# A change to a kernel

A Trainium2 kernel in raw Bass. Each change is traced through the code before it is run; then its result is given, and at the end why.

## The inputs

The reference program's inputs, by name, type and shape:

~~~text
x: float32 [16, 512, 128]
adj: float32 [16, 512, 512]
L0_gnn_W_q: float32 [128, 128]
L0_gnn_W_k: float32 [128, 128]
L0_gnn_W_v: float32 [128, 128]
L0_gnn_W_e: float32 [8, 1]
L0_gnn_W_o: float32 [128, 128]
L1_gnn_fc_w: float32 [128, 1024]
L1_gnn_fc_b: float32 [1024]
L1_gnn_q_w: float32 [128, 1]
L1_gnn_q_b: float32 [1]
L1_gnn_k_w: float32 [128, 1]
L1_gnn_k_b: float32 [1]
L1_gnn_fp_w: float32 [1024, 128]
L1_gnn_fp_b: float32 [128]
~~~

## The kernel

This version passes the check below. Parts that the changes do not touch are left out, as marked.

~~~python
import concourse.bass as bass
from concourse import mybir
from contextlib import ExitStack
def gnn_kernel(nc, x, adj, W_q, W_k, W_v, W_e, W_o, fc_w, fc_b, q_w, q_b, k_w, k_b, fp_w, fp_b, out):
    fp32 = mybir.dt.float32
    bf16 = mybir.dt.bfloat16
    i32 = mybir.dt.int32
    ALU = mybir.AluOpType
    ACT = mybir.ActivationFunctionType
    AX_X = mybir.AxisListType.X
    B, N, D = x.shape
    H = W_e.shape[0]
    HD = D // H
    P = 128
    NT = N // P
    HG = P // 32
    G = H // HG
    NEG = -1000000000.0
# ... lines 19 to 22 left out
    with ctx:
        def sb(name, shape, dt=fp32):
            return ctx.enter_context(nc.sbuf_tensor(name, shape, dt))
        def sem(name):
            return ctx.enter_context(nc.semaphore(name))
        HALF = 2 * H
        PARTS = ((0, 0), (0, 1), (1, 0), (1, 1), (0, 2), (2, 0))
        KR = HD * len(PARTS)
# ... lines 31 to 37 stand in the diff
        wkT = sb("wkT", [P, P])
        wvT = sb("wvT", [P, P])
# ... lines 40 to 47 left out
        wf = sb("wf", [P, D])
        bf = sb("bf", [P, D])
        qw = sb("qw", [P, D])
        kw = sb("kw", [P, D])
        qkcol = sb("qkcol", [P, 2])
        qkb = sb("qkb", [P, 2])
# ... lines 54 to 61 stand in the diff
        nrm = sb("nrm", [P, 2 * H])
        nab = sb("nab", [P, 2 * H])
# ... lines 64 to 66 left out
        X = sb("X", [P, NT, D])
        XR = sb("XR", [P, NT, D])
        A = [sb(f"A{i}", [P, NT, N]) for i in range(2)]
        AT = [sb(f"AT{i}", [P, 2, NT, N]) for i in range(2)]
# ... lines 71 to 74 left out
        V = [sb(f"V{i}", [P, NT, H, 32]) for i in range(2)]
        TE = [sb(f"TE{i}", [P, 2, N]) for i in range(4)]
        XT = sb("XT", [P, N])
        MX = [sb(f"MX{i}", [P, NT, 8]) for i in range(2)]
        OH = sb("OH", [P, NT, N], bf16)
        PT = [sb(f"PT{i}", [P, NT, N], bf16) for i in range(2)]
        OS = sb("OS", [P, G, N])
        RD = [sb(f"RD{i}", [P, G, NT, HG]) for i in range(2)]
        ON = sb("ON", [P, NT, H, HD])
        ONT = sb("ONT", [P, N])
        Y = sb("Y", [P, NT, D])
        ST = sb("ST", [P, NT, 6])
        MV = sb("MV", [P, 2, NT, 2])
# ... lines 88 to 90 left out
        X1 = sb("X1", [P, NT, D])
        CS = sb("CS", [P, 3, NT, D], bf16)
        CR = sb("CR", [P, NT, D])
        XB = sb("XB", [P, NT, D])
        XH = sb("XH", [P, NT, D])
        GT = sb("GT", [P, N])
        Z = sb("Z", [P, NT, D])
# ... lines 98 to 105 stand in the diff
        prod = AT[1][:, 1, 0:2, :].rearrange("p t n -> p (t n)").rearrange("p (h d) -> p h d", h=H)
        gx = X
        gadj = A[0]
# ... lines 109 to 141 left out
        bank = [ctx.enter_context(nc.psum_tensor(f"bank{i}", [P, 512], fp32)) for i in range(8)]
        S_BANK, O_BANK, M_BANK = bank[0:4], bank[4:6], bank[6:8]
        s_w = sem("s_w")
        s_c = sem("s_c")
# ... lines 146 to 153 left out
        s_bad = sem("s_bad")
        s_cnt_ps = sem("s_cnt_ps")
        s_cnt = sem("s_cnt")
        s_ord_ps = sem("s_ord_ps")
        s_flags = sem("s_flags")
# ... lines 159 to 163 left out
        out_st = sem("out_st")
        p_full = sem("p_full")
        p_act = sem("p_act")
        p_dve = sem("p_dve")
# ... lines 168 to 175 left out
        m_act = sem("m_act")
        recip = sem("recip")
# ... lines 178 to 183 stand in the diff
        t_mv = sem("t_mv")
        t_rs = sem("t_rs")
        t_x1 = sem("t_x1")
# ... lines 187 to 193 stand in the diff
        g_proj_ps = sem("g_proj_ps")
        g_proj = sem("g_proj")
# ... lines 196 to 227 left out
        def general_sync(sp):
            with sp.Fori(0, B) as b:
                needed, k = turn(sp, b)
                f = k + 1
                with sp.If(needed > 0):
                    sp.dma_start(gx[:], x[bass.ds(b, 1)].rearrange("o (t p) d -> p (o t) d", p=P)).then_inc(g_in, 16)
                    sp.dma_start(gadj[:], adj[bass.ds(b, 1)].rearrange("o (t p) n -> p (o t) n", p=P)).then_inc(g_in, 16)
                    sp.wait_ge(g_y, f)
                    sp.dma_start(out[bass.ds(b, 1)].rearrange("o (t p) d -> p (o t) d", p=P), gy[:]).then_inc(g_out, 16)
        def general_scalar(act):
            with act.Fori(0, B) as b:
                needed, k = turn(act, b)
                f = k + 1
                with act.If(needed > 0):
                    for layer in (0, 1):
                        with act.Fori(0, NT) as it:
                            t = k * NT + it
                            for h in range(H):
                                r = t * H + h
                                act.wait_ge(g_max[layer], r + 1)
                                nc.scalar.activation(gp[:], gt2[:], ACT.Exp, bias=gmax[:, 0:1],
                                                     accum_out=gsum[:, 0:1]).then_inc(g_exp[layer], 1)
                            if layer:
                                act.wait_ge(g_z, t + 1)
                                nc.scalar.activation(gln[:], gz[:], ACT.Tanh, scale=0.5).then_inc(g_sig, 1)
# ... lines 253 to 265 left out
        def general_gpsimd(pool):
            with pool.Fori(0, B) as b:
                needed, k = turn(pool, b)
                f = k + 1
                with pool.If(needed > 0):
                    for layer in (0, 1):
                        pool.wait_ge(g_var[layer], f)
                        nc.gpsimd.tensor_tensor(grstd[:], gvar[:], mhalf[:, 0:NT], ALU.pow).then_inc(g_rstd[layer], 1)
        def general_vector(dve):
            flat = lambda m: m[:].rearrange("p t n -> p (t n)")
# ... lines 276 to 375 left out
        def general_tensor(pe):
            with pe.Fori(0, B) as b:
                needed, k = turn(pe, b)
                f = k + 1
                with pe.If(needed > 0):
# ... lines 381 to 391 left out
                    with pe.Fori(0, NT) as it:
# ... lines 393 to 411 left out
                        mm(bank[4][:, 0:D], goT[:], woT[:]).then_inc(g_y_ps[0], 1)
# ... lines 413 to 425 left out
                    for h in range(H):
# ... lines 427 to 429 left out
                        mm(bank[3][:], ones[:], gdiag[:].rearrange("p t n -> p (t n)")).then_inc(g_krow_ps, 1)
# ... lines 431 to 448 left out
        class Graph:
            def __init__(self, base, off=0, eng=None, products=None):
                self.base, self.off, self.eng = base, off, eng
                self.static = isinstance(base, int)
                self.products = {} if products is None else products
            def up(self, k):
                return Graph(self.base, self.off + k, self.eng, self.products)
            def at(self, per, i, unit=1):
                if self.static:
                    return ((self.base + self.off) * per + i + 1) * unit
                if per * unit not in self.products:
                    self.products[per * unit] = self.eng.snap(self.base * (per * unit))
                return self.products[per * unit] + (self.off * per + i + 1) * unit
            @property
# ... lines 463 to 504 stand in the diff
        def mbank(name):
# ... lines 506 to 512 stand in the diff
                    pe.wait_ge(stack_in, m.at(12, 11, 16))
                for e in range(2):
# ... lines 515 to 518 left out
                    mm(S_BANK[c][:], QK[par][0:KR, 1, h, jt * P:(jt + 1) * P], QK[par][0:KR, 0, h, :]).then_inc(qk_ready, 1)
            def values(m, quad, par):
# ... lines 521 to 527 stand in the diff
                                            tile_position=(0, 32 * c))
# ... lines 529 to 537 stand in the diff
                if s == HALF - 1 and nxt:
                    scores(nx, 0, 1 - p)
                if bef and s == 1:
# ... lines 541 to 553 stand in the diff
                if s == 4 and nxt:
                    shared("q")
                    pe.wait_ge(p_act, nx.at(8, 0))
                    mm(mbank("q")[:], wqT[:], XT[:]).then_inc(p_full, 1)
                    shared("k")
                    mm(mbank("k")[:], wkT[:], XT[:]).then_inc(p_full, 1)
                if s == 5 and shared("onT", bef):
                    pe.wait_ge(normed, pv.at(2, 1))
                    for t in range(NT):
                        last = nc.tensor.transpose(mbank("onT")[:, t * P:(t + 1) * P],
                                                   ON[:, t, :, :].rearrange("p h d -> p (h d)"), ident[:])
                    last.then_inc(t_full, 1)
                if s == 6 and shared("v", nxt):
                    for t in range(NT):
# ... lines 568 to 574 stand in the diff
                def adjT(j):
                    if shared(f"a{j}", nxt):
                        pe.wait_ge(a_in, nx.at(1, 0, 16))
# ... lines 578 to 596 left out
                if s == 11:
                    if shared("t2g0", main):
                        pe.wait_ge(m_act, n.at(3, 0))
                        for t in range(NT):
                            last = nc.tensor.transpose(mbank("t2g0")[:, t * P:(t + 1) * P], OS[:, 0, t * P:(t + 1) * P],
                                                       ident[:])
                        last.then_inc(m_full, 1)
# ... lines 604 to 632 stand in the diff
                if s == 2 and bef:
                    take(8, pv_done, 7, pv, OS[:, 1, :], O_BANK[1][:], t_act)
                if s == 2 and nxt:
                    take(8, p_full, 0, nx, XT[:], mbank("xT")[:], p_act)
                if s == 4 and nxt:
                    if not (n.static and n.base + n.off == -1):
                        act.wait_ge(spl_out, n.at(1, 0, 16))
                    take(8, p_full, 1, nx, SPL[:, 0, 0, :], mbank("q")[:], p_act)
                    take(8, p_full, 2, nx, SPL[:, 1, 0, :], mbank("k")[:], p_act)
                if s == 6 and bef:
                    take(5, t_full, 1, pv, ONT[:], mbank("onT")[:], t_act)
# ... lines 644 to 653 stand in the diff
                    if s == when and nxt:
                        take(8, p_full, 4 + j, nx, AT[1 - p][:, 0, j, :], mbank(f"a{j}")[:], p_act)
                for k, when in enumerate((10, 12)):
                    if s == when and main:
# ... lines 658 to 668 stand in the diff
                h = g * HG + c
                if s == 0 and e == 0:
# ... lines 671 to 677 left out
                flat = AT[p][:].rearrange("p a t n -> p (a t n)")
                nc.vector.scalar_tensor_tensor(TE[s % 4][:, e, :], flat[:, bass.ds(signs[h] + jt * N, N)],
                                               we[:, h:h + 1], S_BANK[c][:], ALU.mult, ALU.add).then_inc(biased, 1)
            def side(s, part):
                if main and s < NT and part == 0:
                    nc.vector.max(MX[p][:, s, :], A[p][:, s, :]).then_inc(maxed, 1)
                if main and s < NT and part == 1:
                    dve.wait_ge(maxed, n.at(4, s))
                    if s == 0 and not (n.static and n.base + n.off == 0):
                        dve.wait_ge(m_full, n.up(-1).at(3, 2))
                    nc.vector.tensor_scalar(OH[:, s, :], A[p][:, s, :], MX[p][:, s, 0:1], None, ALU.is_ge).then_inc(onehot, 1)
                def norm(g, m, full, ev, per, name, rd):
                    o = mbank(name)[:].rearrange("p (t h c) -> p t h c", t=NT, h=HG)
                    if part == 0:
                        dve.wait_ge(full, m.at(per, ev))
# ... lines 693 to 705 stand in the diff
                    dve.wait_ge(p_act, nx.at(8, 1 + part))
                    nc.vector.tensor_tensor(RES[:, part, :], mbank("qk"[part])[:], SPL[:, part, 0, :],
                                            ALU.subtract).then_inc(p_dve, 1)
                if bef and (s, part) == (8, 0):
                    dve.wait_ge(t_full, pv.at(5, 2))
# ... lines 711 to 740 stand in the diff
                for part in range(2):
# ... lines 742 to 753 stand in the diff
                    pool.wait_ge(p_dve, nx.at(6, a))
                    alone(n)
                    G_.tensor_scalar(SPL[:, a, 1, :], RES[:, a, :], 1.0, 0.0, ALU.mult, ALU.add)
# ... lines 757 to 763 stand in the diff
                pool.drain()
                G_.tensor_tensor(RS[:, layer, :], VAR[:, layer, :], mhalf[:, 0:NT], ALU.pow)
                pool.drain()
                for t in range(NT):
                    last = G_.tensor_scalar(dst[:, t, :], src[:, t, :], NM[:, layer, t:t + 1], RS[:, layer, t:t + 1],
                                            ALU.add, ALU.mult)
                last.then_inc(done, 1)
            def masked(j):
                if nxt:
                    pool.wait_ge(p_dve, nx.at(6, 2 + j))
# ... lines 774 to 855 stand in the diff
                sp.dma_start(X[:], rows(x, nx)).then_inc(x_in, 16)
                if not first and not second:
# ... lines 858 to 865 stand in the diff
                sp.wait_ge(spl_out, parts_out)
                if not first and not second:
                    sp.wait_ge(qk_ready, scored)
                for r, parts in enumerate(PARTS):
                    for a in range(2):
                        sp.dma_start(QK[1 - p][HD * r:HD * r + HD, a, :, :],
                                     scratch[1 - p, :, a, parts[a], :].rearrange("(h d) i -> d h i", h=H)).then_inc(stack_in, 16)
        block = ctx.enter_context(nc.Block())
        @block.sync
        def _(sp):
            for dst, src in ((wq_rows, W_q), (wk_rows, W_k), (wv_rows, W_v), (wo_rows, W_o), (fcw[:], fc_w)):
                sp.dma_start(dst, src).then_inc(s_w, 16)
            sp.dma_start(we[:], W_e.rearrange("h o -> o h").to_broadcast([P, H])).then_inc(s_w, 16)
            sp.dma_start(fcb[:], fc_b.rearrange("(o n) -> o n", o=1)).then_inc(s_w, 16)
            sp.dma_start(fcb8[:], fc_b.rearrange("(h n) -> h n", h=H)).then_inc(s_w, 16)
            sp.dma_start(fpw[:], fp_w.rearrange("(h c) n -> c h n", h=H)).then_inc(s_w, 16)
            sp.dma_start(fpb[:], fp_b.rearrange("(o n) -> o n", o=1).to_broadcast([P, D])).then_inc(s_w, 16)
            sp.dma_start(qw[:], q_w.rearrange("n o -> o n").to_broadcast([P, D])).then_inc(s_w, 16)
            sp.dma_start(kw[:], k_w.rearrange("n o -> o n").to_broadcast([P, D])).then_inc(s_w, 16)
            sp.dma_start(qkcol[:, 0:1], q_w).then_inc(s_w, 16)
            sp.dma_start(qkcol[:, 1:2], k_w).then_inc(s_w, 16)
            sp.dma_start(qkb[:, 0:1], q_b.rearrange("(o n) -> o n", o=1).to_broadcast([P, 1])).then_inc(s_w, 16)
            sp.dma_start(qkb[:, 1:2], k_b.rearrange("(o n) -> o n", o=1).to_broadcast([P, 1])).then_inc(s_w, 16)
# ... lines 889 to 900 stand in the diff
            pool.affine_select(out=tri[:, 0:B], in_=tri[:, 0:B], compare_op=ALU.not_equal, fill=1.0, base=0,
# ... lines 902 to 907 stand in the diff
            for i in range(2):
                last = pool.memset(V[i][:], 1.0)
            last.then_inc(s_vones, 1)
            pool.wait_ge(s_norm, 1)
# ... lines 912 to 925 stand in the diff
            nc.vector.tensor_scalar(wqT[:], bank[0][:, 0:P], float(HD) ** -0.5, None, ALU.mult)
            nc.vector.tensor_copy(wkT[:], bank[0][:, P:2 * P])
# ... lines 928 to 951 left out
            nc.vector.tensor_copy(gst[:, 0:1], ones[:, 0:1]).then_inc(s_fold_in, 1)
# ... lines 953 to 957 left out
            nc.vector.tensor_copy(gst[:, 0:1], ones[:, 0:1]).then_inc(s_norm, 1)
# ... lines 959 to 979 left out
            nc.vector.tensor_scalar(weok[:], gst[:, 3:4], 1e-20, None, ALU.is_ge)
            nc.vector.tensor_copy(gst[:, 0:1], ones[:, 0:1]).then_inc(s_const, 1)
            dve.drain()
# ... lines 983 to 1001 stand in the diff
            for h in range(H):
                nc.tensor.transpose(bank[1 + h // 4][:, (h % 4) * P:(h % 4 + 1) * P], fcw[:, h * D:(h + 1) * D], ident[:])
            nc.tensor.transpose(bank[3][:, 0:H], fcb8[:], ident[0:H, 0:H]).then_inc(s_wT_ps, 1)
            pe.wait_ge(s_fold_in, 1)
            for h in range(H):
                mm(bank[4][:, 0:D], fcT[:, h, :], fpw[:, h, :], h == 0, h == H - 1)
            for h in range(H):
                mm(bank[5][:, 0:D], fcB[:, h, :], fpw[:, h, :], h == 0, h == H - 1)
# ... lines 1010 to 1021 stand in the diff
    import numpy as _np
# ... lines 1023 to 1035 left out
~~~

## The check

Each version is built for the chip and then run in the instruction-level simulator with its race detector on. The run must end, and the outputs must be finite and agree with the reference within bounds. A version can fail by a data race, a semaphore race, a deadlock, NaN or inf, wrong values, a read of memory that it has not written, or a refusal by the build. The simulator fills memory that was never written with NaN and refuses most reads of bytes that still belong to an earlier tile. The race detector takes semaphore waits and drains, with what follows from them, as order. Queue order serves between TensorE's matmuls and transposes, except in the row-tile case below; on another engine it does not order a compute instruction's write after an earlier compute instruction's read, whatever the distance. It also counts as data races, when nothing orders them, two engines on one PSUM bank and 32-partition quadrant, reads included; two matmuls from different row tiles of one tiling mode into one bank and quadrant; and two Pool instructions in which different Q7 cores both read or both write the same 16 partitions, the cores being counted from each operand's start partition. A wait on an engine's compute instruction covers its earlier compute instructions. Most reads of SBUF or PSUM bytes last written under another tensor's name are refused, padding included.

## Change 1, to the kernel above

~~~diff
--- before.py
+++ after.py
@@ -31,7 +31,7 @@
         ident = sb("ident", [P, P])
         identb = sb("identb", [P, P], bf16)
         ones = sb("ones", [P, P])
-        tri = sb("tri", [B, 2 * B])
+        tri = sb("tri", [B, 2 * B + 1])
         mhalf = sb("mhalf", [P, 2 * H])
         phalf = sb("phalf", [P, 2 * H])
         wqT = sb("wqT", [P, P])
@@ -54,8 +54,11 @@
         sgn = sb("sgn", [1, 2 * H], i32)
         gapmin = sb("gapmin", [P, 1])
         wesq = sb("wesq", [P, H])
+        fine = sb("fine", [P, B])
         checks = sb("checks", [P, B])
-        flags = sb("flags", [1, 2 * B], i32)
+        denoms = sb("denoms", [P, B, G * NT * HG])
+        tops = sb("tops", [P, B, NT, 2])
+        flags = sb("flags", [1, 2 * B + 1], i32)
         fcol = sb("fcol", [B, 1])
         weok = sb("weok", [P, 1])
         nsq = sb("nsq", [P, 4 * H])
@@ -98,8 +101,9 @@
         TH = sb("TH", [P, NT, D])
         U = sb("U", [P, NT, D])
         OUT = sb("OUT", [P, NT, D])
-        CK = sb("CK", [P, 4, 2 * NT])
-        CD = sb("CD", [P, 3, G * NT * HG])
+        CD = sb("CD", [P, 1])
+        CK = [A[0][:, t, 0:B * NT * 2].rearrange("p (b t k) -> p b t k", t=NT, k=2) for t in range(4)]
+        CR2 = A[1][:, 0, :].rearrange("p (b r) -> p b r", b=B)
         wq_rows, wk_rows, wv_rows, wo_rows = (A[1][:, 0, i * P:(i + 1) * P] for i in range(4))
         fcT = A[1][:, 1:3, :].rearrange("p t n -> p (t n)").rearrange("p (h d) -> p h d", h=H)
         fcB = AT[1][:, 0, 0:2, :].rearrange("p t n -> p (t n)").rearrange("p (h d) -> p h d", h=H)
@@ -178,6 +182,7 @@
         normed = sem("normed")
         t_full = sem("t_full")
         t_act = sem("t_act")
+        t_th = sem("t_th")
         t_y = sem("t_y")
         t_z = sem("t_z")
         t_u = sem("t_u")
@@ -187,7 +192,6 @@
         t_cs = sem("t_cs")
         t_xb = sem("t_xb")
         t_out = sem("t_out")
-        t_ck = sem("t_ck")
         g_in = sem("g_in")
         g_xT_ps = sem("g_xT_ps")
         g_xT = sem("g_xT")
@@ -463,42 +467,32 @@
             def index(self):
                 return bass.ds(self.base + self.off, 1)
         def bodies(eng, body):
-            body(Graph(0, -1), 1, True, False, False)
-            body(Graph(0), 0, True, True, False)
-            with eng.Fori(1, B - 2, 2) as n:
-                odd = Graph(n, 0, eng)
-                body(odd, 1, True, True, True)
-                body(odd.up(1), 0, True, True, True)
-            body(Graph(B - 1), 1, False, True, True)
-            body(Graph(B), 0, False, False, True)
+            def peeled(m):
+                body(Graph(m), m % 2, *(0 <= m + rel < B for rel in (1, 0, -1, -2)))
+            for m in (-1, 0, 1):
+                peeled(m)
+            with eng.Fori(2, B - 3, 2) as n:
+                even = Graph(n, 0, eng)
+                body(even, 0, True, True, True, True)
+                body(even.up(1), 1, True, True, True, True)
+            for m in range(B - 2, B + 2):
+                peeled(m)
         USES = (
-            ("xT", 0, p_act, 0, 8, 1), ("t2g1", 1, normed, 1, 2, -1), ("q", 0, p_dve, 0, 6, 1), ("k", 1, p_dve, 1, 6, 1),
-            ("onT", 0, t_act, 1, 4, -1), ("v", 1, p_act, 3, 8, 1), ("wo", 0, t_y, 0, 1, -1), ("a0", 1, p_act, 4, 8, 1),
-            ("a1", 0, p_act, 5, 8, 1), ("oh0", 1, m_act, 1, 3, 0), ("t2g0", 0, normed, 0, 2, 0), ("a2", 1, p_act, 6, 8, 1),
-            ("oh1", 0, m_act, 2, 3, 0), ("gather", 1, t_act, 2, 4, -1), ("a3", 0, p_act, 7, 8, 1), ("fold", 1, t_z, 0, 1, -1))
+            ("fold", 1, t_z, 0, 1, -2), ("xT", 0, p_act, 0, 8, 1), ("t2g1", 1, normed, 1, 2, -1), ("q", 0, p_dve, 0, 6, 1),
+            ("k", 1, p_dve, 1, 6, 1), ("onT", 0, t_act, 1, 3, -1), ("v", 1, p_act, 3, 8, 1), ("wo", 0, t_y, 0, 1, -1),
+            ("a0", 1, p_act, 4, 8, 1), ("a1", 0, p_act, 5, 8, 1), ("oh0", 1, m_act, 1, 3, 0), ("t2g0", 0, normed, 0, 2, 0),
+            ("a2", 1, p_act, 6, 8, 1), ("oh1", 0, m_act, 2, 3, 0), ("a3", 1, p_act, 7, 8, 1), ("gather", 0, t_act, 2, 3, -1))
         NAMES = [u[0] for u in USES]
-        def exists(rel, n, has_next, has_before, main):
-            return {1: has_next, 0: main, -1: has_before}[rel]
-        def bank_free(pe, name, n, has_next, main, has_before):
+        def bank_free(pe, name, n):
             i = NAMES.index(name)
-            flags_now = {1: has_next, 0: main, -1: has_before}
-            for back in range(i - 2, -1, -2):
-                _, _, s, ev, per, rel = USES[back]
-                if flags_now[rel]:
-                    pe.wait_ge(s, n.up(rel).at(per, ev))
-                    return
-            if n.static:
-                m = n.base + n.off - 1
-                flags_then = {1: -1 <= m < B - 1, 0: 0 <= m < B, -1: 1 <= m}
-                if m < -1:
-                    return
-            else:
-                flags_then = {1: True, 0: True, -1: False}
-            for back in range(len(USES) - 1 - ((len(USES) - 1 - i) % 2), -1, -2):
-                _, _, s, ev, per, rel = USES[back]
-                if flags_then[rel]:
-                    pe.wait_ge(s, n.up(rel - 1).at(per, ev))
-                    return
+            for turn_back in (0, 1):
+                first_back = i - 2 if turn_back == 0 else len(USES) - 1 - ((len(USES) - 1 - i) % 2)
+                for back in range(first_back, -1, -2):
+                    _, _, s, ev, per, rel = USES[back]
+                    m = n.up(rel - turn_back)
+                    if not m.static or 0 <= m.base + m.off < B:
+                        pe.wait_ge(s, m.at(per, ev))
+                        return
         def rows(src, m):
             src = src[m.index] if not m.static else src[m.base + m.off:m.base + m.off + 1]
             return src.rearrange("o (t p) d -> p (o t) d", p=P)
@@ -506,7 +500,7 @@
             return M_BANK[USES[NAMES.index(name)][1]]
         def mm(o, l, r, start=True, stop=True):
             return nc.tensor.matmul(o, l, r, start=start, stop=stop)
-        def fast_tensor(pe, n, p, nxt, main, bef):
+        def fast_tensor(pe, n, p, nxt, main, bef, bef2):
             def scores(m, s, par):
                 g, jt, hp = s // (2 * NT), (s // 2) % NT, s % 2
                 if s == 0:
@@ -521,7 +515,7 @@
                 g, jt = quad // NT, quad % NT
                 pe.wait_ge(exped, m.at(HALF, 2 * quad + 1))
                 if jt == 0 and not (m.static and m.base + m.off == 0):
-                    pe.wait_ge(*((m_act, m.up(-1).at(3, 0)) if g == 0 else (t_act, m.up(-1).at(4, 0))))
+                    pe.wait_ge(*((m_act, m.up(-1).at(3, 0)) if g == 0 else (t_act, m.up(-1).at(3, 0))))
                 for c in range(HG):
                     last = nc.tensor.matmul(O_BANK[g][32 * c:32 * c + 32, :], V[par][:, jt, g * HG + c, :],
                                             TE[(2 * quad + c // 2) % 4][:, c % 2, :], start=jt == 0, stop=jt == NT - 1,
@@ -529,9 +523,9 @@
                 last.then_inc(pv_done, 1)
             def shared(name, when=True):
                 if when:
-                    bank_free(pe, name, n, nxt, main, bef)
+                    bank_free(pe, name, n)
                 return when
-            nx, pv = n.up(1), n.up(-1)
+            nx, pv, pv2 = n.up(1), n.up(-1), n.up(-2)
             for s in range(HALF):
                 if main and s < HALF - 1:
                     scores(n, s + 1, p)
@@ -541,13 +535,18 @@
                     values(pv, 2 * NT - 1, 1 - p)
                 if main and s >= 3 and s % 2:
                     values(n, (s - 3) // 2, p)
+                if s == 1 and shared("fold", bef2):
+                    pe.wait_ge(t_act, pv2.at(3, 2))
+                    for t in range(NT):
+                        last = mm(mbank("fold")[:, t * P:(t + 1) * P], GT[:, t * P:(t + 1) * P], wf[:])
+                    last.then_inc(t_full, 1)
                 if s == 2 and shared("xT", nxt):
                     pe.wait_ge(x_in, nx.at(1, 0, 16))
                     for t in range(NT):
                         last = nc.tensor.transpose(mbank("xT")[:, t * P:(t + 1) * P], X[:, t, :], ident[:])
                     last.then_inc(p_full, 1)
                 if s == 3 and shared("t2g1", bef):
-                    pe.wait_ge(t_act, pv.at(4, 0))
+                    pe.wait_ge(t_act, pv.at(3, 0))
                     for t in range(NT):
                         last = nc.tensor.transpose(mbank("t2g1")[:, t * P:(t + 1) * P], OS[:, 1, t * P:(t + 1) * P], ident[:])
                     last.then_inc(t_full, 1)
@@ -568,7 +567,7 @@
                         last = mm(mbank("v")[:, t * P:(t + 1) * P], XT[:, t * P:(t + 1) * P], wvT[:])
                     last.then_inc(p_full, 1)
                 if s == 7 and shared("wo", bef):
-                    pe.wait_ge(t_act, pv.at(4, 1))
+                    pe.wait_ge(t_act, pv.at(3, 1))
                     for t in range(NT):
                         last = mm(mbank("wo")[:, t * P:(t + 1) * P], ONT[:, t * P:(t + 1) * P], woT[:])
                     last.then_inc(t_full, 1)
@@ -604,29 +603,30 @@
                     adjT(2)
                 if s == 12:
                     onehotT(1)
-                    if shared("gather", bef):
-                        pe.wait_ge(t_cs, pv.at(1, 0))
-                        pe.wait_ge(m_act, pv.at(3, 2))
-                        for k in range(3):
-                            for j in range(NT):
-                                last = mm(mbank("gather")[:], CS[:, k, j, :], PT[1 - p][:, j, :], k == 0 and j == 0,
-                                          k == 2 and j == NT - 1)
-                        last.then_inc(t_full, 1)
                 if s == 13:
                     adjT(3)
-                    if shared("fold", bef):
-                        pe.wait_ge(t_act, pv.at(4, 2))
-                        for t in range(NT):
-                            last = mm(mbank("fold")[:, t * P:(t + 1) * P], GT[:, t * P:(t + 1) * P], wf[:])
+                if s >= 13 and bef:
+                    k = s - 13
+                    if k == 0:
+                        shared("gather")
+                        pe.wait_ge(m_act, pv.at(3, 2))
+                    pe.wait_ge(t_cs, pv.at(3, k))
+                    for j in range(NT):
+                        last = mm(mbank("gather")[:], CS[:, k, j, :], PT[1 - p][:, j, :], k == 0 and j == 0,
+                                  k == 2 and j == NT - 1)
+                    if k == 2:
                         last.then_inc(t_full, 1)
-        def fast_scalar(act, n, p, nxt, main, bef):
-            nx, pv = n.up(1), n.up(-1)
+                if bef and not nxt and not main and s == 10:
+                    pe.wait_ge(s_bad, 1)
+                    mm(S_BANK[0][0:B, 0:1], checks[:], ones[:, 0:1]).then_inc(s_cnt_ps, 1)
+                    pe.wait_ge(s_cnt, 1)
+                    mm(S_BANK[1][0:1, 0:2 * B + 1], fcol[:], tri[:]).then_inc(s_ord_ps, 1)
+        def fast_scalar(act, n, p, nxt, main, bef, bef2):
+            nx, pv, pv2 = n.up(1), n.up(-1), n.up(-2)
             def take(per, sem_, ev, m, out_, in_, done):
                 act.wait_ge(sem_, m.at(per, ev))
                 nc.scalar.copy(out_, in_).then_inc(done, 1)
             for s in range(HALF):
-                if s == 13 and bef:
-                    take(5, t_full, 3, pv, GT[:], mbank("gather")[:], t_act)
                 if main:
                     act.wait_ge(biased, n.at(2 * HALF, 2 * s + 1))
                     nc.scalar.activation(TE[s % 4][:], TE[s % 4][:], ACT.Exp).then_inc(exped, 1)
@@ -644,10 +644,8 @@
                 if s == 7 and nxt:
                     act.wait_ge(p_full, nx.at(8, 3))
                     act.wait_ge(s_vones, 1)
-                    for t in range(NT):
-                        last = nc.scalar.copy(V[1 - p][:, t, :, 0:HD],
-                                              mbank("v")[:, t * P:(t + 1) * P].rearrange("p (h d) -> p h d", h=H))
-                    last.then_inc(p_act, 1)
+                    nc.scalar.copy(V[1 - p][:, :, :, 0:HD].rearrange("p t h d -> p (t h) d"),
+                                   mbank("v")[:].rearrange("p (h d) -> p h d", d=HD)).then_inc(p_act, 1)
                 if s == 10 and main:
                     take(8, pv_done, 3, n, OS[:, 0, :], O_BANK[0][:], m_act)
                 for j, when in enumerate((8, 9, 11, 13)):
@@ -658,11 +656,55 @@
                         act.wait_ge(m_full, n.at(3, 2 * k))
                         nc.scalar.copy(PT[p][:, 2 * k:2 * k + 2, :].rearrange("p t n -> p (t n)"),
                                        mbank(f"oh{k}")[:].bitcast(bf16)).then_inc(m_act, 1)
-                if s == 14 and bef:
-                    act.wait_ge(t_z, pv.at(1, 0))
-                    nc.scalar.activation(TH[:], Z[:], ACT.Tanh, scale=0.5).then_inc(t_act, 1)
-        def fast_vector(dve, n, p, nxt, main, bef):
-            nx, pv = n.up(1), n.up(-1)
+                if s == 3 and bef2:
+                    act.wait_ge(t_z, pv2.at(1, 0))
+                    nc.scalar.activation(TH[:], Z[:], ACT.Tanh, scale=0.5).then_inc(t_th, 1)
+                if s == 15 and bef:
+                    take(5, t_full, 3, pv, GT[:], mbank("gather")[:], t_act)
+        def which_need_general(dve):
+            m2, b2, l2, w2 = CK
+            dve.drain()
+            nc.vector.tensor_scalar(m2, tops[:], -1.0, 1.0, ALU.mult, ALU.add)
+            dve.drain()
+            nc.vector.tensor_scalar(b2, m2, NEG, None, ALU.mult)
+            dve.drain()
+            nc.vector.tensor_scalar(w2, b2, 0.0, None, ALU.max)
+            nc.vector.tensor_scalar(m2, b2, 0.0, None, ALU.min)
+            dve.drain()
+            nc.vector.tensor_scalar(l2, m2, 0.01, None, ALU.mult)
+            nc.vector.tensor_tensor(b2, w2, m2, ALU.subtract)
+            dve.drain()
+            nc.vector.tensor_tensor(l2, l2, w2, ALU.add)
+            nc.vector.tensor_tensor(b2[:, :, :, 0], b2[:, :, :, 0], b2[:, :, :, 1], ALU.add)
+            dve.drain()
+            nc.vector.tensor_tensor(l2[:, :, :, 0], l2[:, :, :, 0], l2[:, :, :, 1], ALU.subtract)
+            nc.vector.tensor_scalar(b2[:, :, :, 0], b2[:, :, :, 0], 2.0 ** -21, None, ALU.mult)
+            dve.drain()
+            nc.vector.tensor_scalar(b2[:, :, :, 0], b2[:, :, :, 0], gapmin[:, 0:1], None, ALU.add)
+            dve.drain()
+            nc.vector.tensor_tensor(w2[:, :, :, 0], l2[:, :, :, 0], b2[:, :, :, 0], ALU.is_ge)
+            nc.vector.tensor_scalar(CR2, denoms[:], 1e20, None, ALU.is_le)
+            dve.drain()
+            nc.vector.scalar_tensor_tensor(CR2, denoms[:], 1e-30, CR2, ALU.is_ge, ALU.mult)
+            nc.vector.tensor_reduce(checks[:], w2[:, :, :, 0], AX_X, ALU.min)
+            dve.drain()
+            nc.vector.tensor_reduce(fine[:], CR2, AX_X, ALU.min)
+            nc.vector.tensor_scalar(checks[:], checks[:], weok[:, 0:1], None, ALU.mult)
+            dve.drain()
+            nc.vector.tensor_tensor(checks[:], checks[:], fine[:], ALU.mult)
+            dve.drain()
+            nc.vector.tensor_scalar(checks[:], checks[:], -1.0, 1.0, ALU.mult, ALU.add).then_inc(s_bad, 1)
+            dve.wait_ge(s_cnt_ps, 1)
+            nc.vector.tensor_scalar(fcol[:], S_BANK[0][0:B, 0:1], 0.5, None, ALU.is_ge).then_inc(s_cnt, 1)
+            dve.wait_ge(s_ord_ps, 1)
+            nc.vector.tensor_copy(flags[:], S_BANK[1][0:1, 0:2 * B + 1]).then_inc(s_flags, 1)
+        def where_needed(eng, general):
+            eng.wait_ge(s_flags, 1)
+            how_many = eng.value_load(flags[0:1, 2 * B:2 * B + 1], min_val=0, max_val=B)
+            with eng.If(how_many > 0):
+                general(eng)
+        def fast_vector(dve, n, p, nxt, main, bef, bef2):
+            nx, pv, pv2 = n.up(1), n.up(-1), n.up(-2)
             def bias(s, e):
                 g, jt, hp = s // (2 * NT), (s // 2) % NT, s % 2
                 c = 2 * hp + e
@@ -693,13 +735,17 @@
                         nc.vector.reciprocal(rd[:, g, :, :], o[:, :, :, HD]).then_inc(recip, 1)
                     else:
                         dve.wait_ge(recip, m.at(2, g))
-                        for t in range(NT):
-                            last = nc.vector.tensor_tensor(
-                                ON[:, t, g * HG:(g + 1) * HG, :], o[:, t, :, 0:HD],
-                                rd[:, g, t, :].rearrange("p (h o) -> p h o", o=1).to_broadcast([P, HG, HD]), ALU.mult)
-                        last.then_inc(normed, 1)
+                        nc.vector.tensor_tensor(
+                            ON[:, :, g * HG:(g + 1) * HG, :], o[:, :, :, 0:HD],
+                            rd[:, g, :, :].rearrange("p t (h o) -> p t h o", o=1).to_broadcast([P, NT, HG, HD]),
+                            ALU.mult).then_inc(normed, 1)
                 if s == 4 and bef:
                     norm(1, pv, t_full, 0, 5, "t2g1", RD[1 - p])
+                if (s, part) == (5, 0) and bef:
+                    nc.vector.tensor_copy(denoms[:, pv.index, :].rearrange("p o r -> p (o r)"),
+                                          RD[1 - p][:].rearrange("p g t h -> p (g t h)"))
+                if (s, part) == (4, 0) and main:
+                    nc.vector.tensor_copy(tops[:, n.index, :, :].rearrange("p o t k -> p (o t) k"), MX[p][:, :, 0:2])
                 if s == 12 and main:
                     norm(0, n, m_full, 1, 3, "t2g0", RD[p])
                 if s == 5 and nxt:
@@ -711,30 +757,29 @@
                     dve.wait_ge(xr_in, pv.at(1, 0, 16))
                     nc.vector.tensor_tensor(Y[:].rearrange("p t d -> p (t d)"), mbank("wo")[:],
                                             XR[:].rearrange("p t d -> p (t d)"), ALU.add).then_inc(t_y, 1)
-                if bef and (s, part) in ((8, 1), (15, 1)):
-                    layer = int(s == 15)
-                    src = (Y, U)[layer]
-                    dve.wait_ge(*((t_y, pv.at(1, 0)) if layer == 0 else (t_u, pv.at(1, 0))))
-                    for t in range(NT):
-                        nc.vector.bn_stats(ST[:, t, :], src[:, t, :])
-                if bef and ((s, part) == (9, 0) or (s, part) == (15, 1)):
-                    layer = int(s == 15)
-                    dve.drain()
-                    for t in range(NT):
-                        last = nc.vector.bn_aggr(MV[:, layer, t, :], ST[:, t, :])
-                    last.then_inc(t_mv, 1)
+                for layer, src, m, made, stats_at, mean_at, when in (
+                        (0, Y, pv, t_y, (8, 1), (9, 0), bef), (1, U, pv2, t_u, (5, 1), (6, 1), bef2)):
+                    if when and (s, part) == stats_at:
+                        dve.wait_ge(made, m.at(1, 0))
+                        for t in range(NT):
+                            nc.vector.bn_stats(ST[:, t, :], src[:, t, :])
+                    if when and (s, part) == mean_at:
+                        dve.drain()
+                        for t in range(NT):
+                            last = nc.vector.bn_aggr(MV[:, layer, t, :], ST[:, t, :])
+                        last.then_inc(t_mv, 1)
                 for j, when in enumerate(((9, 1), (10, 1), (12, 0), (14, 1))):
                     if nxt and (s, part) == when:
                         dve.wait_ge(p_act, nx.at(8, 4 + j))
                         nc.vector.tensor_scalar(MT[:, j, :], AT[1 - p][:, 0, j, :], 0.0, -BIG, ALU.is_equal,
                                                 ALU.mult).then_inc(p_dve, 1)
-                if bef and (s, part) == (14, 0):
-                    dve.wait_ge(t_full, pv.at(5, 4))
-                    dve.wait_ge(t_xb, pv.at(1, 0))
+                if bef2 and (s, part) == (2, 1):
+                    dve.wait_ge(t_full, pv2.at(5, 4))
+                    dve.wait_ge(t_xb, pv2.at(1, 0))
                     nc.vector.tensor_tensor(Z[:].rearrange("p t d -> p (t d)"), mbank("fold")[:],
                                             XB[:].rearrange("p t d -> p (t d)"), ALU.add).then_inc(t_z, 1)
-                if bef and (s, part) == (15, 0):
-                    dve.wait_ge(t_act, pv.at(4, 3))
+                if bef2 and (s, part) == (5, 0):
+                    dve.wait_ge(t_th, pv2.at(1, 0))
                     nc.vector.scalar_tensor_tensor(U[:].rearrange("p t d -> p (t d)"), TH[:].rearrange("p t d -> p (t d)"), 0.5,
                                                    XH[:].rearrange("p t d -> p (t d)"), ALU.mult, ALU.add).then_inc(t_u, 1)
             for s in range(HALF):
@@ -742,12 +787,14 @@
                     if main:
                         bias(s, part)
                     side(s, part)
-        def fast_gpsimd(pool, n, p, nxt, main, bef):
-            nx, pv = n.up(1), n.up(-1)
+                    if bef and not nxt and not main and (s, part) == (9, 0):
+                        which_need_general(dve)
+        def fast_gpsimd(pool, n, p, nxt, main, bef, bef2):
+            nx, pv, pv2 = n.up(1), n.up(-1), n.up(-2)
             G_ = nc.gpsimd
             def alone(m):
                 if not m.static:
-                    G_.tensor_tensor(CD[:, 0, 0:1], mhalf[:, 0:1], mhalf[:, 0:1], ALU.mult)
+                    G_.tensor_tensor(CD[:], mhalf[:, 0:1], mhalf[:, 0:1], ALU.mult)
             flat = lambda m: m[:].rearrange("p t d -> p (t d)")
             if nxt:
                 for a in range(2):
@@ -757,7 +804,7 @@
                     pool.drain()
                     G_.tensor_tensor(SPL[:, a, 2, :], RES[:, a, :], SPL[:, a, 1, :], ALU.subtract).then_inc(p_pool, 1)
             def scale(layer, dst, src, done):
-                pool.wait_ge(t_mv, pv.at(2, layer))
+                pool.wait_ge(t_mv, (pv, pv2)[layer].at(2, layer))
                 alone(n)
                 G_.tensor_scalar(VAR[:, layer, :], MV[:, layer, :, 1], 1.0, EPS, ALU.mult, ALU.add)
                 G_.tensor_scalar(NM[:, layer, :], MV[:, layer, :, 0], -1.0, 0.0, ALU.mult, ALU.add)
@@ -774,82 +821,41 @@
                     G_.tensor_tensor(AT[1 - p][:, 1, j, :], AT[1 - p][:, 0, j, :], MT[:, j, :], ALU.subtract)
                     pool.drain()
                     G_.tensor_tensor(AT[1 - p][:, 0, j, :], AT[1 - p][:, 0, j, :], MT[:, j, :], ALU.add).then_inc(p_pool, 1)
-            if bef:
-                q = 1 - p
-                m2 = CK[:, 0, :].rearrange("p (t k) -> p t k", t=NT)
-                b2 = CK[:, 1, :].rearrange("p (t k) -> p t k", t=NT)
-                l2 = CK[:, 2, :].rearrange("p (t k) -> p t k", t=NT)
-                w2 = CK[:, 3, :].rearrange("p (t k) -> p t k", t=NT)
-                G_.tensor_scalar(m2, MX[q][:, :, 0:2], -1.0, 1.0, ALU.mult, ALU.add)
-                pool.drain()
-                G_.tensor_scalar(b2, m2, NEG, 0.0, ALU.mult, ALU.add)
-                pool.drain()
-                G_.tensor_scalar(w2, b2, 0.0, 0.0, ALU.max, ALU.add)
-                G_.tensor_scalar(m2, b2, 0.0, 0.0, ALU.min, ALU.add)
-                pool.drain()
-                G_.tensor_scalar(l2, m2, 0.01, 0.0, ALU.mult, ALU.add)
-                pool.wait_ge(recip, pv.at(2, 1))
-                G_.tensor_tensor(b2, w2, m2, ALU.subtract)
-                pool.drain()
-                G_.tensor_tensor(l2, l2, w2, ALU.add)
-                G_.tensor_tensor(b2[:, :, 0], b2[:, :, 0], b2[:, :, 1], ALU.add)
-                pool.drain()
-                G_.tensor_tensor(l2[:, :, 0], l2[:, :, 0], l2[:, :, 1], ALU.subtract)
-                G_.tensor_scalar(b2[:, :, 0], b2[:, :, 0], 2.0 ** -21, gapmin[:, 0:1], ALU.mult, ALU.add)
-                pool.drain()
-                G_.tensor_tensor(l2[:, :, 0], l2[:, :, 0], b2[:, :, 0], ALU.subtract)
-                pool.drain()
-                G_.tensor_scalar(w2[:, :, 0], l2[:, :, 0], 0.0, None, ALU.is_ge)
-                r = RD[q][:].rearrange("p g t h -> p (g t h)")
-                G_.tensor_scalar(CD[:, 0, :], r, 1e20, None, ALU.is_le)
-                G_.tensor_scalar(CD[:, 1, :], r, 1e-30, None, ALU.is_ge)
-                pool.drain()
-                G_.tensor_tensor(CD[:, 2, :], CD[:, 0, :], CD[:, 1, :], ALU.mult)
-                pool.drain()
-                for half_ in (16, 8, 4):
-                    G_.tensor_tensor(CD[:, 2, 0:half_], CD[:, 2, 0:half_], CD[:, 2, half_:2 * half_], ALU.mult)
-                    pool.drain()
-                G_.tensor_tensor(w2[:, :, 0], w2[:, :, 0], CD[:, 2, 0:NT], ALU.mult)
-                pool.drain()
-                G_.tensor_tensor(w2[:, 0:2, 0], w2[:, 0:2, 0], w2[:, 2:4, 0], ALU.mult)
-                pool.drain()
-                bcol = checks[:, pv.base + pv.off:pv.base + pv.off + 1] if pv.static else checks[:, bass.ds(pv.base + pv.off, 1)]
-                G_.tensor_tensor(bcol, w2[:, 0:1, 0], w2[:, 1:2, 0], ALU.mult).then_inc(t_ck, 1)
+            if bef2:
+                scale(1, OUT, U, t_out)
+                pool.wait_ge(t_out, pv2.at(1, 0))
+                pool.dma_start(rows(out, pv2), OUT[:]).then_inc(out_st, 16)
             if bef:
                 scale(0, X1, Y, t_x1)
                 pool.drain()
-                G_.tensor_scalar(flat(CS[:, 0]), flat(X1), 1.0, 0.0, ALU.mult, ALU.add)
+                G_.tensor_scalar(flat(CS[:, 0]), flat(X1), 1.0, 0.0, ALU.mult, ALU.add).then_inc(t_cs, 1)
                 pool.drain()
                 G_.tensor_tensor(flat(CR), flat(X1), flat(CS[:, 0]), ALU.subtract)
                 pool.drain()
-                G_.tensor_scalar(flat(CS[:, 1]), flat(CR), 1.0, 0.0, ALU.mult, ALU.add)
+                G_.tensor_scalar(flat(CS[:, 1]), flat(CR), 1.0, 0.0, ALU.mult, ALU.add).then_inc(t_cs, 1)
                 pool.drain()
                 G_.tensor_tensor(flat(CS[:, 2]), flat(CR), flat(CS[:, 1]), ALU.subtract).then_inc(t_cs, 1)
-                for t in range(NT):
-                    G_.tensor_tensor(XB[:, t, :], X1[:, t, :], bf[:], ALU.add)
+            masked(0)
+            if bef:
+                G_.tensor_tensor(XB[:], X1[:], bf[:].rearrange("p (o d) -> p o d", o=1).to_broadcast([P, NT, D]), ALU.add)
                 G_.tensor_scalar(flat(XH), flat(X1), 1.0, 0.5, ALU.mult, ALU.add).then_inc(t_xb, 1)
-            masked(0)
-            masked(1)
-            if bef:
-                scale(1, OUT, U, t_out)
-                pool.wait_ge(t_out, pv.at(1, 0))
-                pool.dma_start(rows(out, pv), OUT[:]).then_inc(out_st, 16)
-            masked(2)
-            masked(3)
-            if bef:
-                pool.wait_ge(out_st, pv.at(1, 0, 16))
-        def fast_sync(sp, n, p, nxt, main, bef):
-            nx, pv = n.up(1), n.up(-1)
+            for j in range(1, NT):
+                masked(j)
+            if bef2:
+                pool.wait_ge(out_st, pv2.at(1, 0, 16))
+        def fast_sync(sp, n, p, nxt, main, bef, bef2):
+            nx, pv, pv2 = n.up(1), n.up(-1), n.up(-2)
             first = n.static and n.base + n.off == -1
             second = n.static and n.base + n.off == 0
             at = lambda m, *a: m.at(*a) if m.static else sp.snap(m.at(*a))
+            pv_first = pv.static and pv.base + pv.off == 0
             if nxt:
                 x_free = at(n, 8, 0)
                 parts_made, parts_out = at(nx, 6, 1), at(nx, 1, 0, 16)
                 if not first and not second:
                     onehots, scored = at(n.up(-1), 4, 3), at(n, 2 * HALF, 0)
-            if bef:
-                y_made = at(pv, 1, 0)
+            if bef and not pv_first:
+                added = at(pv2, 1, 0)
             if nxt:
                 if not first:
                     sp.wait_ge(p_full, x_free)
@@ -858,8 +864,9 @@
                     sp.wait_ge(onehot, onehots)
                 sp.dma_start(A[1 - p][:], rows(adj, nx)).then_inc(a_in, 16)
             if bef:
+                if not pv_first:
+                    sp.wait_ge(t_y, added)
                 sp.dma_start(XR[:], rows(x, pv)).then_inc(xr_in, 16)
-                sp.wait_ge(t_y, y_made)
             if nxt:
                 sp.wait_ge(p_pool, parts_made)
                 sp.dma_start(scratch[1 - p], SPL[:]).then_inc(spl_out, 16)
@@ -889,12 +896,11 @@
             bodies(sp, lambda *a: fast_sync(sp, *a))
             last = Graph(B - 1)
             sp.wait_ge(out_st, last.at(1, 0, 16))
-            sp.wait_ge(s_flags, 1)
-            general_sync(sp)
+            where_needed(sp, general_sync)
         @block.gpsimd
         def _(pool):
             pool.memset(ident[:], 0.0).then_inc(s_c, 1)
-            pool.memset(tri[:], 0.0).then_inc(s_c, 1)
+            pool.memset(tri[:, 0:2 * B], 0.0).then_inc(s_c, 1)
             pool.wait_ge(s_c, 2)
             pool.affine_select(out=ident[:], in_=ident[:], compare_op=ALU.not_equal, fill=1.0, base=0,
                                pattern=[[-1, P]], channel_multiplier=1).then_inc(s_c, 1)
@@ -902,6 +908,7 @@
                                pattern=[[-1, B]], channel_multiplier=1).then_inc(s_c, 1)
             pool.affine_select(out=tri[:, B:2 * B], in_=tri[:, B:2 * B], compare_op=ALU.is_ge, fill=1.0, base=0,
                                pattern=[[-1, B]], channel_multiplier=1).then_inc(s_c, 1)
+            pool.memset(tri[:, 2 * B:2 * B + 1], 1.0).then_inc(s_c, 1)
             pool.memset(ones[:], 1.0).then_inc(s_c, 1)
             pool.memset(mhalf[:], -0.5).then_inc(s_c, 1)
             pool.memset(phalf[:], 0.5).then_inc(s_c, 1)
@@ -912,14 +919,12 @@
             nc.gpsimd.tensor_tensor(nrm[:, 0:2 * H], nsq[:, 0:2 * H], phalf[:], ALU.pow).then_inc(s_root, 1)
             pool.wait_ge(s_const, 1)
             bodies(pool, lambda *a: fast_gpsimd(pool, *a))
-            pool.wait_ge(s_flags, 1)
-            general_gpsimd(pool)
+            where_needed(pool, general_gpsimd)
         @block.scalar
         def _(act):
             act.wait_ge(s_const, 1)
             bodies(act, lambda *a: fast_scalar(act, *a))
-            act.wait_ge(s_flags, 1)
-            general_scalar(act)
+            where_needed(act, general_scalar)
         @block.vector
         def _(dve):
             dve.wait_ge(s_wT_ps, 1)
@@ -983,19 +988,10 @@
             for h in range(H):
                 signs.append(dve.value_load(sgn[0:1, h:h + 1], min_val=0, max_val=NT * N))
             bodies(dve, lambda *a: fast_vector(dve, *a))
-            dve.wait_ge(t_ck, Graph(B - 1).at(1, 0))
-            nc.vector.tensor_scalar(checks[:], checks[:], weok[:, 0:1], None, ALU.mult)
-            dve.drain()
-            nc.vector.tensor_scalar(checks[:], checks[:], -1.0, 1.0, ALU.mult, ALU.add).then_inc(s_bad, 1)
-            dve.wait_ge(s_cnt_ps, 1)
-            nc.vector.tensor_scalar(fcol[:], bank[0][0:B, 0:1], 0.5, None, ALU.is_ge).then_inc(s_cnt, 1)
-            dve.wait_ge(s_ord_ps, 1)
-            nc.vector.tensor_copy(flags[:], bank[1][0:1, 0:2 * B]).then_inc(s_flags, 1)
-            dve.wait_ge(s_flags, 1)
-            general_vector(dve)
+            where_needed(dve, general_vector)
         @block.tensor
         def _(pe):
-            pe.wait_ge(s_c, 8)
+            pe.wait_ge(s_c, 9)
             pe.wait_ge(s_w, 16 * WEIGHT_LOADS)
             for i, w in enumerate((wq_rows, wk_rows, wv_rows, wo_rows)):
                 nc.tensor.transpose(bank[0][:, i * P:(i + 1) * P], w, ident[:])
@@ -1010,12 +1006,7 @@
             mm(bank[6][:, 0:4 * H], ones[:], nsq[:]).then_inc(s_fold_ps, 1)
             pe.wait_ge(s_const, 1)
             bodies(pe, lambda *a: fast_tensor(pe, *a))
-            pe.wait_ge(s_bad, 1)
-            mm(bank[0][0:B, 0:1], checks[:], ones[:, 0:1]).then_inc(s_cnt_ps, 1)
-            pe.wait_ge(s_cnt, 1)
-            mm(bank[1][0:1, 0:2 * B], fcol[:], tri[:]).then_inc(s_ord_ps, 1)
-            pe.wait_ge(s_flags, 1)
-            general_tensor(pe)
+            where_needed(pe, general_tensor)
 _INS = ['x', 'adj', 'L0_gnn_W_q', 'L0_gnn_W_k', 'L0_gnn_W_v', 'L0_gnn_W_e', 'L0_gnn_W_o', 'L1_gnn_fc_w', 'L1_gnn_fc_b',
         'L1_gnn_q_w', 'L1_gnn_q_b', 'L1_gnn_k_w', 'L1_gnn_k_b', 'L1_gnn_fp_w', 'L1_gnn_fp_b']
 def kernel(**inputs):
~~~

### Trace

1. The diff in order.
 - `tri` and `flags` gain one column. New: `fine`, `denoms`, `tops`. `CD` shrinks. `CK` becomes four views of `A[0]`, and `CR2` is a view of `A[1]`.
 - Semaphore `t_th` in, `t_ck` out.
 - `bodies` runs m from -1 to B+1 with a fourth flag `bef2`. `USES` is reordered and `bank_free` rewritten.
 - PE: fold moves to s=1 of the next body, gather spreads over s=13 to 15, and the flag matmuls move to m=B, s=10.
 - ACT: one V copy, Tanh at s=3 under `bef2`, GT at s=15.
 - DVE: `which_need_general`, `where_needed`, a one-instruction norm, copies into `denoms` and `tops`, and layer 1 delayed by a body.
 - Pool: checks removed, `scale(1)` first, three `t_cs` increments, XB in one instruction.
 - SP: XR waits for `t_y` of pv2. `s_c` counts to 9. `where_needed` on all engines.

2. Sizes. `CR2` views a 512-column row as b rows that must match `denoms[P, B, G*NT*HG]`. With one bank per N columns, N=512 and NT=4; D=128 and H=8 give HD=16 and G=2, so r=32 and B=16. `CK` uses 16*4*2=128 columns of 512. New storage is about 2.6 KiB per partition less 0.5 KiB removed, a small growth.

3. Loop coverage. `Fori(2, B-3, 2)` gives n=2,4,...,12 and covers m=2 to 13; peeled are -1,0,1 and 14 to 17. Parity is m%2. Inside the loop n+1≤14 and n-2≥0, so all four flags hold.

4. Do the bank waits follow the issue order? The list alternates 1,0,1,0,..., and PE issues fold s=1, xT 2, t2g1 3, q and k 4, onT 5, v 6, wo 7, t2g0 11 and then a2, oh1 12, a3 and gather 13. `adjT(3)` precedes gather. The calls for a0, a1 and oh0 are in left-out lines.
 - Body 2, xT: the turn-back search starts at 15, gather, m=0, `t_act` at 3; that gather was in body 1.
 - Body 1, xT: gather is graph -1, skipped; oh1 of graph 0 is taken.
 - Body 16, fold: a3 and a2 fall out of range, oh0 of graph 15 is taken.
 - Body 17, fold: t2g1 of graph 15, `normed`. Each is the last real user.

5. Event counts. `t_full` per graph is t2g1, onT, wo, gather in body g+1 and fold in body g+2 at s=1, before t2g1 of g+1 at s=3: 5g to 5g+4 in order. `t_act` now has OS, ONT, GT: three. `t_mv`: layer 1 of m-2 at (6,1), layer 0 of m-1 at (9,0), so 2g, 2g+1, 2g+2 in order. `s_c` has nine increments.

6. Can PE hang in the gather? At s=13 it needs `t_cs` 3g+1. Pool reaches it after `scale(1)` on (6,1) and `scale(0)` on (9,0). All three CS writes precede `masked(0)`, which needs (9,1). No wait points back to PE at s=13 or later. GT at ACT s=15 follows its Exp, so `values` is not held.

7. Does delaying layer 1 leave a buffer overwritten early?
 - U: written at (5,0) of m; Pool read it in body m-1 before `t_xb`, which DVE awaits at (2,1).
 - XB and XH: Pool rewrites them in body m after `scale(1)`, whose `t_mv` follows DVE's reads at (2,1) and (5,0).
 - Z and TH: Z is rewritten after DVE waited `t_th`; TH is rewritten after `t_z`, later than the U read.
 - CS: rewritten after `t_mv` of (9,0), which follows (2,1), hence fold and the prior gather.
 - GT: ACT waits the next gather, which PE issues after fold.
 - X1: Pool's wait on layer 1's `t_mv` follows DVE's `t_xb` wait.

8. ST is shared by both layers on DVE, where queue order does not cover a write after a read. The bn_stats at (8,1) waits `t_y`, raised by DVE at (8,0), after the aggr of (6,1); the one at (5,1) waits `t_u` likewise. Covered.

9. XR: the load for pv waits `t_y` of pv2, the last reader. At m=1 `pv_first` skips the wait, correctly.

10. `tops` is copied at (4,0), after (3,1) waited `maxed` for all four tiles. `denoms` is copied at (5,0), after (4,1) waited `recip` for g=1. Graphs 0 to 15 are all written by body 16 at (5,0), before (9,0).

11. `which_need_general` overwrites A. Could PE still be reading? A[0] last held graph 14, transposed in body 13, and A[1] graph 15, in body 14; DVE waited `p_act` for those tiles. DVE's own reads end before the leading drain. Inside, each dependent pair has a drain: m2 is rewritten after the NEG product is drained, w2 by is_ge after its add, CR2 in place after one. Operands are VectorE on SBUF, except the two reads of `S_BANK` at the end, with at most three free dims.

12. Flag matmuls at m=16. `main` and `nxt` are false, so no scores use S_BANK; `s_bad` covers DVE's last bias reads. DVE blocks at (9,0) while PE needs s≤9: wo needs ONT, from normed at (4,1). PE reaches s=10 without DVE past (9,0). K=16, output [1,33], and the `tri` column is memset to 1.0 and covered by `s_c`=9.

13. Flags now come before the fast tail ends. Could the general part overwrite live buffers? SP waits `out_st` of graph 15 first, which follows Pool's OUT, U, TH and Z of body 17, so gx and gadj load late. Writes before `g_in`, if any, are in left-out lines.

14. Merged instructions. The norm is P by t, h, d: three free dims, one PSUM input and one SBUF broadcast, within the 3-D patterns the Trainium skill gives for tensor_tensor. The V copy groups (t h) at stride 32, which is uniform. XB's broadcast is a legal step of zero in SBUF.

15. No fault is established. The riskiest new access is reuse of A for the check arithmetic, closed by `p_act` and the leading drain; next is XB/XH against the delayed layer 1, closed by `t_mv` of (6,1). What remains is left-out code, mostly general-path aliases. A pass is the likely result.

Verdict before the run: it passes the check (chance of passing: 79 in 100).

### Result

The version passed the check.

## Why change 1 passed

A near version deadlocked:

~~~text
DeadlockException: Deadlock detected!
simulate(): machine quiescent with 17 timeline(s) still parked — deadlock:
  Core 0: PL waits for DVE, DVE waits for PE, PE waits for PL.
  The program has branches, so an instruction said to be still to come may never run.
  Core 0: PL is stuck at I-492 (TensorTensor, kernel.py:797): t_mv (Sem141) is 3 and must be >= 4. DVE I-2819 (BNStatsAggregate, kernel.py:769) adds 1 on each pass of its loop, and DVE is stuck in that loop at I-8855; 10 more instructions would add to it.
  Core 0:
~~~

From that version to this one:

~~~diff
--- before.py
+++ after.py
@@ -805,5 +805,5 @@
                     G_.tensor_tensor(SPL[:, a, 2, :], RES[:, a, :], SPL[:, a, 1, :], ALU.subtract).then_inc(p_pool, 1)
             def scale(layer, dst, src, done):
-                pool.wait_ge(t_mv, pv.at(2, layer))
+                pool.wait_ge(t_mv, (pv, pv2)[layer].at(2, layer))
                 alone(n)
                 G_.tensor_scalar(VAR[:, layer, :], MV[:, layer, :, 1], 1.0, EPS, ALU.mult, ALU.add)
@@ -823,6 +823,4 @@
                     G_.tensor_tensor(AT[1 - p][:, 0, j, :], AT[1 - p][:, 0, j, :], MT[:, j, :], ALU.add).then_inc(p_pool, 1)
             if bef2:
-                if not (pv2.static and pv2.base + pv2.off == 0):
-                    pool.wait_ge(out_st, pv2.up(-1).at(1, 0, 16))
                 scale(1, OUT, U, t_out)
                 pool.wait_ge(t_out, pv2.at(1, 0))
@@ -844,4 +842,6 @@
             for j in range(1, NT):
                 masked(j)
+            if bef2:
+                pool.wait_ge(out_st, pv2.at(1, 0, 16))
         def fast_sync(sp, n, p, nxt, main, bef, bef2):
             nx, pv, pv2 = n.up(1), n.up(-1), n.up(-2)
~~~

The easiest place to break is Pool's new order. `scale(1, OUT, U, t_out)` now comes before `scale(0, X1, Y, t_x1)` and the `CS` writes that PE's gather awaits, so its wait must name a `t_mv` event that DVE can raise before needing the gather.

The code decides this. DVE raises `t_mv` for graph m-2, layer 1, at (6,1) of body m, and for graph m-1, layer 0, at (9,0). The line `pool.wait_ge(t_mv, (pv, pv2)[layer].at(2, layer))` picks pv2 for layer 1. In body 2 that is graph 0: 0*2+1+1 = 2. The values raised by then are 1 in body 1, and 2 and 3 in body 2, so it is met.

The near version used `pv.at(2, layer)`. In body 2 that is 1*2+1+1 = 4, an event of body 3. Its message shows this: `t_mv` is 3 and must be >= 4, with PL waiting for DVE, DVE for PE and PE for PL. PE's wait is likely `pe.wait_ge(t_cs, pv.at(3, k))`, and DVE likely stands at a later bias whose scores PE has not issued; the message does not name those waits.

On a chip. No chip run of this version is shown, and a pass in the simulator leaves that open.

The trace in hindsight. The forecast was right. Step 6 decided it: Pool passes `scale(1)` on (6,1) and `scale(0)` on (9,0), both before the gather at s=13. Step 5 supplies the order of the `t_mv` events. Neither step evaluates Pool's threshold, 2 in body 2, which is the number the near version got wrong.



The trace does not check `OUT` against its store; `pool.wait_ge(out_st, pv2.at(1, 0, 16))` at the end of the body closes that. Step 4 for a0, a1 and oh0 and step 13 for early general-path writes rested on left-out lines. The pass settles the first in the simulator, and the second only if the simulator's input takes the branch `eng.If(how_many > 0)`, which nothing shown tells.

To carry over. When one stage of a software pipeline is delayed by a body and moved ahead of another on its queue, evaluate each wait's threshold for the first body that runs both, and check that the producer can reach it before needing anything issued after that wait.
